# Reordering of the kernel's tail: coefficient splitting, residual matmuls, tree output and result stores across all engines

A Trainium2 kernel in raw Bass, reviewed for correctness before it was run.

## The reference

~~~python
import numpy as np
import jax
import jax.numpy as jnp
def _softmax(x, axis=-1):
    return jax.nn.softmax(x, axis=axis)
def _gelu(x):
    return jax.nn.gelu(x, approximate=True)
def _silu(x):
    return jax.nn.silu(x)
def _sigmoid(x):
    return jax.nn.sigmoid(x)
def _layernorm(x, axis=-1, eps=1e-05):
    m = jnp.mean(x, axis=axis, keepdims=True)
    v = jnp.var(x, axis=axis, keepdims=True)
    return (x - m) / jnp.sqrt(v + eps)
def _scatter_add(tgt, idx, src, axis=0):
    return tgt.at[idx].add(src)
def _segment_sum(src, seg, n):
    return jax.ops.segment_sum(src, seg, n)
kernel_name = 'mk_early_fusion_d1_tok_img768_r4_90fc40'
def setup_inputs(seed: int=0):
    np.random.seed(seed)
    _w = jnp.asarray
    def _rec_inputs():
        import jax
        import jax.numpy as jnp
        _rk = jax.random.key(seed)
        x = -0.00016672 + 0.999947 * jax.random.normal(jax.random.fold_in(_rk, 1), (8, 96, 96, 3), jnp.float32)
        txt = 0.000359596 + 1.00025 * jax.random.normal(jax.random.fold_in(_rk, 2), (8, 128, 192), jnp.float32)
        return (x, txt)
    x, txt = _rec_inputs()
    def _L0_tok_setup():
        import jax, jax.numpy as jnp
        import numpy as np
        PATCH = 16
        HIDDEN = 192
        def extract_patches(x, p):
            B, H, W, C = x.shape
            Hp, Wp = (H // p, W // p)
            x = x.reshape(B, Hp, p, Wp, p, C)
            x = x.transpose(0, 1, 3, 2, 4, 5)
            return x.reshape(B, Hp * Wp, p * p * C)
        key = jax.random.key(seed)
        k1, k2, k3, k4, k5 = jax.random.split(key, 5)
        B, H, W, C = (64, 96, 96, 3)
        num_patches = (H // PATCH) ** 2
        patch_dim = PATCH * PATCH * C
        contactMap = jax.random.normal(k1, (B, H, W, C), dtype=jnp.float32)
        W_proj = jax.random.normal(k2, (patch_dim, HIDDEN), dtype=jnp.float32) * (1.0 / np.sqrt(patch_dim))
        b_proj = jnp.zeros((HIDDEN,), dtype=jnp.float32)
        cls_token = jax.random.normal(k3, (1, 1, HIDDEN), dtype=jnp.float32) * 0.05
        pos_embedding = jax.random.normal(k4, (num_patches + 1, HIDDEN), dtype=jnp.float32) * 0.05
        return {'contactMap': contactMap, 'W_proj': W_proj, 'b_proj': b_proj, 'cls_token': cls_token, 'pos_embedding': pos_embedding}
    _L0_tok_all = _L0_tok_setup()
    _L0_tok_in = {k: v for k, v in _L0_tok_all.items() if k in ('W_proj', 'b_proj', 'cls_token', 'pos_embedding')}
    del _L0_tok_all
    def _L0_attn_setup():
        import jax, jax.numpy as jnp
        import numpy as np
        B, S, D = (2, 512, 192)
        H, STRIDE = (12, 8)
        HD = D // H
        def _stride_mask(S, stride, causal):
            i = jnp.arange(S)[:, None]
            j = jnp.arange(S)[None, :]
            strided = j % stride == 0
            if causal:
                strided = strided & (j <= i)
            return strided | (j == i) | (j == i - 1)
        key = jax.random.key(seed)
        k0, k1, k2 = jax.random.split(key, 3)
        x = jax.random.normal(k0, (B, S, D), dtype=jnp.float32)
        qkv_w = jax.random.normal(k1, (3 * D, D), dtype=jnp.float32) * 0.02
        qkv_b = jnp.zeros((3 * D,), dtype=jnp.float32)
        out_w = jax.random.normal(k2, (D, D), dtype=jnp.float32) * 0.02
        out_b = jnp.zeros((D,), dtype=jnp.float32)
        return {'x': x, 'qkv_w': qkv_w, 'qkv_b': qkv_b, 'out_w': out_w, 'out_b': out_b}
    _L0_attn_all = _L0_attn_setup()
    _L0_attn_in = {k: v for k, v in _L0_attn_all.items() if k in ('qkv_w', 'qkv_b', 'out_w', 'out_b')}
    del _L0_attn_all
    def _L0_ffn_setup():
        import jax, jax.numpy as jnp
        import numpy as np
        DEPTH = 11
        def _fff_forward(inputs, weights_in, weights_out, depth=DEPTH):
            B, S, _ = inputs.shape
            n_nodes = weights_in.shape[0]
            max_index = n_nodes - 1
            all_logits = jnp.einsum('bsd,nd->bsn', inputs, weights_in)
            def step(prev_idx, _):
                sel = jnp.clip(prev_idx, 0, max_index)
                logits = jnp.take_along_axis(all_logits, sel[..., None], axis=-1)[..., 0]
                new_idx = jnp.clip(2 * sel + 1 + (logits > 0).astype(sel.dtype), 0, max_index)
                return (new_idx, (logits, new_idx))
            idx0 = jnp.zeros((B, S), dtype=jnp.int32)
            _, (logits_seq, idx_seq) = jax.lax.scan(step, idx0, None, length=depth - 1)
            logits = jnp.concatenate([jnp.zeros((1, B, S), all_logits.dtype), logits_seq], axis=0)
            node_idx = jnp.concatenate([idx0[None], idx_seq], axis=0)
            act = jax.nn.gelu(logits, approximate=False)
            onehot = jax.nn.one_hot(node_idx, n_nodes, dtype=act.dtype)
            coeff = jnp.einsum('dbs,dbsn->bsn', act, onehot)
            return jnp.einsum('bsn,nd->bsd', coeff, weights_out)
        key = jax.random.key(seed)
        k1, k2, k3 = jax.random.split(key, 3)
        B, S, D = (4, 1024, 192)
        n_nodes = 2 * DEPTH - 1
        return {'inputs': jax.random.normal(k1, (B, S, D), dtype=jnp.float32), 'weights_in': jax.random.normal(k2, (n_nodes, D), dtype=jnp.float32), 'weights_out': jax.random.normal(k3, (n_nodes, D), dtype=jnp.float32)}
    _L0_ffn_all = _L0_ffn_setup()
    _L0_ffn_in = {k: v for k, v in _L0_ffn_all.items() if k in ('weights_in', 'weights_out')}
    del _L0_ffn_all
    return {'x': x, 'txt': txt, 'L0_tok_W_proj': _L0_tok_in['W_proj'], 'L0_tok_b_proj': _L0_tok_in['b_proj'], 'L0_tok_cls_token': _L0_tok_in['cls_token'], 'L0_tok_pos_embedding': _L0_tok_in['pos_embedding'], 'L0_attn_qkv_w': _L0_attn_in['qkv_w'], 'L0_attn_qkv_b': _L0_attn_in['qkv_b'], 'L0_attn_out_w': _L0_attn_in['out_w'], 'L0_attn_out_b': _L0_attn_in['out_b'], 'L0_ffn_weights_in': _L0_ffn_in['weights_in'], 'L0_ffn_weights_out': _L0_ffn_in['weights_out']}
def reference(x, txt, L0_tok_W_proj, L0_tok_b_proj, L0_tok_cls_token, L0_tok_pos_embedding, L0_attn_qkv_w, L0_attn_qkv_b, L0_attn_out_w, L0_attn_out_b, L0_ffn_weights_in, L0_ffn_weights_out):
    import jax
    import jax.numpy as jnp
    def _L0_tok_ref(contactMap, W_proj, b_proj, cls_token, pos_embedding):
        import jax, jax.numpy as jnp
        import numpy as np
        PATCH = 16
        HIDDEN = 192
        def extract_patches(x, p):
            B, H, W, C = x.shape
            Hp, Wp = (H // p, W // p)
            x = x.reshape(B, Hp, p, Wp, p, C)
            x = x.transpose(0, 1, 3, 2, 4, 5)
            return x.reshape(B, Hp * Wp, p * p * C)
        B = contactMap.shape[0]
        patches = extract_patches(contactMap, PATCH)
        enc = jnp.einsum('bnd,dh->bnh', patches, W_proj) + b_proj
        cls = jnp.broadcast_to(cls_token.astype(contactMap.dtype), (B, 1, enc.shape[-1]))
        enc = jnp.concatenate([cls, enc], axis=1)
        return enc + pos_embedding
    def _L0_attn_ref(x, qkv_w, qkv_b, out_w, out_b):
        import jax, jax.numpy as jnp
        import numpy as np
        B, S, D = (2, 512, 192)
        H, STRIDE = (12, 8)
        HD = D // H
        def _stride_mask(S, stride, causal):
            i = jnp.arange(S)[:, None]
            j = jnp.arange(S)[None, :]
            strided = j % stride == 0
            if causal:
                strided = strided & (j <= i)
            return strided | (j == i) | (j == i - 1)
        Bx, Sx, Dx = x.shape
        qkv = x @ qkv_w.T + qkv_b
        qkv = qkv.reshape(Bx, Sx, 3, H, HD)
        q, k, v = jnp.transpose(qkv, (2, 0, 3, 1, 4))
        scale = HD ** (-0.5)
        attn = jnp.einsum('bhid,bhjd->bhij', q, k) * scale
        mask = _stride_mask(Sx, STRIDE, True)
        attn = jnp.where(mask[None, None], attn, -jnp.inf)
        a = jax.nn.softmax(attn, axis=-1)
        a = jnp.nan_to_num(a, nan=0.0)
        out = jnp.einsum('bhij,bhjd->bhid', a, v)
        out = jnp.transpose(out, (0, 2, 1, 3)).reshape(Bx, Sx, Dx)
        return out @ out_w.T + out_b
    def _L0_ffn_ref(inputs, weights_in, weights_out):
        import jax, jax.numpy as jnp
        import numpy as np
        DEPTH = 11
        def _fff_forward(inputs, weights_in, weights_out, depth=DEPTH):
            B, S, _ = inputs.shape
            n_nodes = weights_in.shape[0]
            max_index = n_nodes - 1
            all_logits = jnp.einsum('bsd,nd->bsn', inputs, weights_in)
            def step(prev_idx, _):
                sel = jnp.clip(prev_idx, 0, max_index)
                logits = jnp.take_along_axis(all_logits, sel[..., None], axis=-1)[..., 0]
                new_idx = jnp.clip(2 * sel + 1 + (logits > 0).astype(sel.dtype), 0, max_index)
                return (new_idx, (logits, new_idx))
            idx0 = jnp.zeros((B, S), dtype=jnp.int32)
            _, (logits_seq, idx_seq) = jax.lax.scan(step, idx0, None, length=depth - 1)
            logits = jnp.concatenate([jnp.zeros((1, B, S), all_logits.dtype), logits_seq], axis=0)
            node_idx = jnp.concatenate([idx0[None], idx_seq], axis=0)
            act = jax.nn.gelu(logits, approximate=False)
            onehot = jax.nn.one_hot(node_idx, n_nodes, dtype=act.dtype)
            coeff = jnp.einsum('dbs,dbsn->bsn', act, onehot)
            return jnp.einsum('bsn,nd->bsd', coeff, weights_out)
        return _fff_forward(inputs, weights_in, weights_out)
    h = _L0_tok_ref(x, L0_tok_W_proj, L0_tok_b_proj, L0_tok_cls_token, L0_tok_pos_embedding)
    h = jnp.concatenate([h, txt], axis=1)
    h = h + _L0_attn_ref(_layernorm(h, axis=-1), L0_attn_qkv_w, L0_attn_qkv_b, L0_attn_out_w, L0_attn_out_b)
    h = h + _L0_ffn_ref(_layernorm(h, axis=-1), L0_ffn_weights_in, L0_ffn_weights_out)
    return h
_drawn_inputs = setup_inputs
def setup_inputs(seed=0):
    import zlib
    import numpy as np
    out = dict(_drawn_inputs(seed))
    spreads = {'L0_tok_b_proj': (0.0, 0.1), 'L0_attn_qkv_b': (0.0, 0.1), 'L0_attn_out_b': (0.0, 0.1)}
    factors = {}
    for name, (base, spread) in spreads.items():
        noise = np.random.default_rng([zlib.crc32(name.encode()), seed]).standard_normal(out[name].shape)
        drawn = base * np.exp(spread * noise) if base else spread * noise
        out[name] = jnp.asarray(drawn.astype(out[name].dtype))
    for name, factor in factors.items():
        out[name] = (out[name] * factor).astype(out[name].dtype)
    return out
~~~

## The kernel before

This version passed the check below.

Parts that the change does not touch are left out, as marked.

~~~python
from contextlib import ExitStack
import concourse.bass as bass
from concourse import mybir
ALU = mybir.AluOpType
ACT = mybir.ActivationFunctionType
F32 = mybir.dt.float32
BF16 = mybir.dt.bfloat16
F32R = mybir.dt.float32r
AX_X = mybir.AxisListType.X
B = 8
IMG = 37
TXT = 128
S = IMG + TXT
D = 192
H, HD = 12, 16
HALF, HH = D // 2, H // 2
KC = 6
STRIDE = 8
KT = (S + STRIDE - 1) // STRIDE
KI = (IMG + STRIDE - 1) // STRIDE
IB = 3
NODES = 21
EPS = 1e-5
SCALE = HD ** -0.5
DX = D + NODES
WX = 3 * D + NODES
SLOTS = 1 + TXT
TILES = ([("txt", b, 1) for b in range(0, 4)] + [("img", 0, 3), ("img", 3, 3), ("img", 6, 2)]
         + [("txt", b, 1) for b in range(4, 8)])
N = len(TILES)
PATCH_LOADS = [(0, 1), (1, 2), (2, 4), (4, 6)]
TEXTS = [n for n in range(N) if TILES[n][0] == "txt"]
IMAGES = [n for n in range(N) if TILES[n][0] == "img"]
TEXT_RUNS = [(0, 0, 4), (7, 4, 4)]
RUNS = [(0, 1, 2, 3), (4,), (5,), (6,), (7, 8, 9, 10)]
TURNS = [(0, 1), (2, 3), (4,), (5,), (6,), (7, 8), (9, 10)]
TAILS = [(0, 7), (7, 10), (10, 11)]
OUT_SETS = [[(0, 1), (2, 3), (4, 5), (6,)], [(7, 8)], [(9, 10)]]
ADDS = [(g, s) for g in range(len(TAILS)) for s in OUT_SETS[g]]
ADDS_ORDER = [i for i, (g, _) in enumerate(ADDS) if g] + [i for i, (g, _) in enumerate(ADDS) if g == 0]
ROW_LEVEL5 = NODES
ROW_LEVEL6 = ROW_LEVEL5 + 11
ROW_REST = ROW_LEVEL6 + 5
ROWS = ROW_REST + 1
STACK = 3 * ROWS
def rows(n):
    kind, _, count = TILES[n]
    return TXT if kind == "txt" else IMG * count
def keys(n):
    kind, _, count = TILES[n]
    return KT if kind == "txt" else KI * count
RANGES = ["x0", "x1", "im"]
PARTS = ["k0", "k1", "v0", "v1", "q0", "q1"]
def qkv(r, parts=PARTS):
    return [("qkv", r, p) for p in parts]
FRONT = (qkv("x0", ["k0", "k1"]) + [("turn", 2), ("turn", 3), ("turn", 4)] + qkv("x0", ["v0", "v1"])
         + qkv("im", ["k0", "k1", "v0", "v1"]) + [("turn", 5), ("turn", 6), ("means",)] + qkv("x0", ["q0", "q1"])
         + [("gain",)] + qkv("im", ["q0", "q1"]) + [("dots", 0)])
UNITS_AT = {
# ... lines 60 to 69 left out
UNITS = [u for u in FRONT if u[0] != "turn"] + [u for s in sorted(UNITS_AT) for u in UNITS_AT[s]]
PREPARE_AT = {1: [("qk", 0)], 2: [("qk", 1)], 4: [("spread", 4)], 5: [("spread", 5)], 6: [("spread", 6)],
              7: [("spread", 7)]}
LAG_VALUES, LAG_PROJECT = 1, 2
STEPS = N + LAG_PROJECT
VECTOR_READS = ("dots", "means")
RING = 2
# ... lines 77 to 92 left out
def build(nc, patch_in, emb_in, txt, wqkv, bqkv, wo, wo_rows_in, wout,
          ident_d, identb_d, mask_txt_d, mask_img_d, mask_end_d, head_cols_d, parts,
          out):
    with ExitStack() as ctx:
        def sb(name, shape, dt=F32):
            return ctx.enter_context(nc.sbuf_tensor(name, shape, dt))
        def sem(name):
            return ctx.enter_context(nc.semaphore(name))
# ... lines 101 to 163 left out
        bank = [ctx.enter_context(nc.psum_tensor(f"bank{i}", [128, 512], F32)) for i in range(8)]
        R = bank[0:2]
        B_SC, B_BAND, B_PT, B_PV, B_PROJ, B_FF = bank[2:8]
        B_EMB = [B_PV, B_PROJ, B_FF]
        B_LN = [B_SC, B_BAND, B_PT]
        ld_ident, ld_masks, ld_heads, ld_emb = sem("ld_ident"), sem("ld_masks"), sem("ld_heads"), sem("ld_emb")
        ld_patch = [sem(f"ld_patch{i}") for i in range(len(PATCH_LOADS))]
        ld_txt = [sem(f"ld_txt{i}") for i in range(len(TEXT_RUNS))]
        ld_wqkv, ld_wo, ld_ff = sem("ld_wqkv"), sem("ld_wo"), sem("ld_ff")
        expo_set, pads_set, small_set, ones_set = sem("expo_set"), sem("pads_set"), sem("small_set"), sem("ones_set")
        emb_done, emb_out = sem("emb_done"), sem("emb_out")
        stats1, moments1, eps1, rstd1 = sem("stats1"), sem("moments1"), sem("eps1"), sem("rstd1")
        w_hi, w_lo = sem("w_hi"), sem("w_lo")
        xn_ready, xnT_psum = sem("xn_ready"), sem("xnT_psum")
        xnT_hi, xnT_lo = sem("xnT_hi"), sem("xnT_lo")
        unit_done = sem("unit_done")
        unit_out, befores_set = sem("unit_out"), sem("befores_set")
        dots_ready, dots_added = sem("dots_ready"), sem("dots_added")
        qk_ready = {r: sem(f"qk_ready_{r}") for r in RANGES}
        spread_ready = sem("spread_ready")
        sc_psum, max_ready, sc_shifted, sc_exp = sem("sc_psum"), sem("max_ready"), sem("sc_shifted"), sem("sc_exp")
        sum_ready, inv_ready, p_ready = sem("sum_ready"), sem("inv_ready"), sem("p_ready")
        bandp_ready, pb_ready = sem("bandp_ready"), sem("pb_ready")
        p_psum, pT_ready, band_parts, band_ready = sem("p_psum"), sem("pT_ready"), sem("band_parts"), sem("band_ready")
        pv_psum, oT_ready = sem("pv_psum"), sem("oT_ready")
        proj_psum, h2_ready = sem("proj_psum"), sem("h2_ready")
        stats2, moments2, eps2, rstd2 = sem("stats2"), sem("moments2"), sem("eps2"), sem("rstd2")
        centred, average_set, dev_ready = sem("centred"), sem("average_set"), sem("dev_ready")
        gelu_ready, tree, co_ready = sem("gelu_ready"), sem("tree"), sem("co_ready")
        co_parts, co_high, co_first_high, co_first_ready = sem("co_parts"), sem("co_high"), sem("co_first_high"), sem("co_first_ready")
        kept = sem("kept")
        wout_split, wout_ready, ident_r_set = sem("wout_split"), sem("wout_ready"), sem("ident_r_set")
        coT_psum, coT_ready = sem("coT_psum"), sem("coT_ready")
        ff_psum, res_ready, stored = sem("ff_psum"), sem("res_ready"), sem("stored")
        def tokens(text, image, n):
            _, first, count = TILES[n]
            if TILES[n][0] == "txt":
                return text[:, first] if len(text.shape) == 3 else text[:, :, first]
            cols = slice(first * IMG, (first + count) * IMG)
            return image[:, cols] if len(image.shape) == 2 else image[:, :, cols]
        def turned_tokens(i, part):
            tiles = TURNS[i]
            n, b = tiles[0], B_LN[i % len(B_LN)][0:HALF, :]
            if len(tiles) == 2:
                first = TILES[n][1]
                return xnT_x[part][:, :, first:first + 2, :], b.rearrange("p (b g t) -> p g b t", b=2, g=2)
# ... lines 210 to 217 left out
        def scores(buf, n):
            k = keys(n) + 2
            return buf[0:rows(n), 0:H * k].rearrange("p (h k) -> p h k", h=H)
        def half_heads(view, half, lo, hi):
            return view[:, half * HH:(half + 1) * HH, lo:hi]
        def per_head(view, k):
            return view.unsqueeze(2).broadcast_to([view.shape[0], H, k])
        def two(view, n, cols=128):
            return view[:, 0:2 * cols].rearrange("p (g t) -> p g t", g=2)[:, :, 0:rows(n)]
        def ff_place(n):
            for tiles_of, banks in zip(OUT_SETS, ((B_SC, B_PT, B_BAND, B_FF), (B_PV,), (B_PROJ,))):
                for b, tiles in zip(banks, tiles_of):
                    if n in tiles:
                        return b, D * tiles.index(n)
        def co_banks(g):
            return (R, R[1:2], R[0:1])[g]
        def qk_operands(r, half, w):
            if r == "im":
                return qk_i[:, w, half], q_i[:, half], kv_i[:, half, 1 - w:1 - w + B * IMG]
            b = 4 * RANGES.index(r)
            return (qk_x[:, w, half, b:b + 4], q_x[:, half, b:b + 4], kv_x[:, half, b:b + 4, 1 - w:1 - w + TXT])
        def coefficient_parts(g):
            lo, hi = TAILS[g]
            return (co_stack[:, lo:hi, 0:3:2, :], co_stack[:, lo:hi, 1, :],
                    co[:, lo:hi, :].unsqueeze(2).broadcast_to([128, hi - lo, 2, ROWS]))
        def turned(g):
            return turned_before(g) + (TAILS[g][1] - TAILS[g][0] + 3) // 4
        def turned_before(g):
            return sum((hi - lo + 3) // 4 for lo, hi in TAILS[1:(g or len(TAILS))])
        block = ctx.enter_context(nc.Block())
        @block.sync
        def _(sp):
            sp.dma_start(emb_sb[:, :], emb_in).then_inc(ld_emb, 16)
            for i, (a, b) in enumerate(PATCH_LOADS):
                if i == 2:
                    sp.dma_start(wqkv_sb[:, :, :], wqkv).then_inc(ld_wqkv, 16)
                    sp.dma_start(bqkv_sb[:, :], bqkv).then_inc(ld_wqkv, 16)
                sp.dma_start(patch_sb[:, a:b, :], patch_in[:, a:b, :]).then_inc(ld_patch[i], 16)
            sp.dma_start(wo_rows[:, :, :, :], wo_rows_in).then_inc(ld_ff, 16)
            sp.dma_start(wo_sb[:, :, 0:D], wo).then_inc(ld_wo, 16)
            sp.dma_start(wout_sb[:, :], wout).then_inc(ld_wo, 16)
            sp.dma_start(parts_sb[:, :], parts).then_inc(ld_wo, 16)
            results, kept_results = 0, 0
            for i in ADDS_ORDER:
                g, tiles = ADDS[i]
                if g:
                    results += 1
                    sp.wait_ge(res_ready, results)
                else:
                    kept_results += 1
                    sp.wait_ge(kept, kept_results)
                a, m = tiles[0], rows(tiles[0])
                sp.dma_start(out[0:m, a:a + len(tiles), :], h2[0:m, a:a + len(tiles), 0:D]).then_inc(stored, 16)
            sp.wait_ge(stored, 16 * len(ADDS))
        @block.gpsimd
        def _(pool):
            nc.gpsimd.memset(expo[:, :], -0.5).then_inc(expo_set, 1)
            nc.gpsimd.memset(mv1[:, :, :], 0.0).then_inc(small_set, 1)
            nc.gpsimd.memset(mv2[:, :, :], 0.0).then_inc(small_set, 1)
            nc.gpsimd.memset(h2[:, IMAGES[0]:IMAGES[-1] + 1, D:DX], 0.0).then_inc(small_set, 1)
            nc.gpsimd.memset(co[:, :, 0:1], 0.0).then_inc(small_set, 1)
            nc.gpsimd.memset(kv_i[:, :, 0:1], 0.0).then_inc(pads_set, 1)
            nc.gpsimd.memset(average[:, :], 1.0 / D).then_inc(average_set, 1)
            pool.wait_ge(expo_set, 1)
            def inverse_deviation(rs, raised, mv, tiles, eps_sem, rstd_sem, count):
                nc.gpsimd.tensor_scalar(raised[:, tiles], mv[:, tiles, 1], EPS, None, ALU.add).then_inc(eps_sem, 1)
                pool.wait_ge(eps_sem, count)
                nc.gpsimd.tensor_tensor(rs[:, tiles], raised[:, tiles], expo[:, tiles], ALU.pow).then_inc(rstd_sem, 1)
            for i, tiles in enumerate(RUNS):
                pool.wait_ge(moments1, tiles[-1] + 1)
                inverse_deviation(rs1, dev1, mv1, slice(tiles[0], tiles[-1] + 1), eps1, rstd1, i + 1)
            pool.wait_ge(ld_ident, 16)
            nc.gpsimd.tensor_copy(ident_r[:, :], ident[:, :]).then_inc(ident_r_set, 1)
            pool.wait_ge(rstd1, len(RUNS))
            nc.gpsimd.tensor_tensor(dev1[:, :], dev1[:, :], rs1[:, :], ALU.mult).then_inc(dev_ready, 1)
            def befores():
                pool.wait_ge(unit_out, out_of_bank(("qkv", "im", "v1")))
                nc.gpsimd.tensor_copy(kv_x[:, :, :, 0], kv_i[:, :, IMG::IMG]).then_inc(befores_set, 1)
            def products(r, half):
                pool.wait_ge(unit_out, out_of_bank(("qkv", r, f"q{half}")))
                for w in range(2):
                    o, q, k = qk_operands(r, half, w)
                    nc.gpsimd.tensor_tensor(o, q, k, ALU.mult).then_inc(qk_ready[r], 1)
            def head_mask(m):
                return head_cols[:, :].unsqueeze(1).unsqueeze(3).broadcast_to([HALF, 4, HH, m])
# ... lines 303 to 321 left out
            def normalise(n):
                m, k = rows(n), keys(n)
                pool.wait_ge(inv_ready, n + 1)
                s = scores(sc[:, n % RING, :], n)
                nc.gpsimd.tensor_tensor(bandp[0:m, n].rearrange("p w h -> p h w"), s[:, :, k:k + 2],
# ... lines 327 to 338 left out
            def band_sum(n):
                pool.wait_ge(band_parts, n + 1)
                nc.gpsimd.tensor_tensor(bandv[:, n % RING, 1, :, 0:rows(n)], bandv[:, n % RING, 1, :, 0:rows(n)],
                                        bandv[:, n % RING, 0, :, 0:rows(n)], ALU.add).then_inc(band_ready, 1)
            pool.wait_ge(ld_heads, 16)
            pool.wait_ge(pads_set, 1)
            pool.wait_ge(unit_out, out_of_bank(("qkv", "x0", "v1")))
            for b in range(4):
                spread_text_keys(b)
# ... lines 348 to 351 left out
            for s in range(STEPS):
# ... lines 353 to 356 left out
                for what, i in PREPARE_AT.get(s, []):
                    if what == "spread":
                        pool.wait_ge(unit_out, out_of_bank(("qkv", "x1", "v1")))
                        spread_text_keys(i)
                        spread_image_keys(i)
                    else:
                        if i == 0:
                            pool.wait_ge(befores_set, 1)
                        products("x1", i)
                for g, (lo, hi) in enumerate(TAILS):
                    if s == hi - 1 + LAG_PROJECT:
                        pool.wait_ge(moments2, hi)
                        inverse_deviation(rs2, rs2, mv2, slice(lo, hi), eps2, rstd2, g + 1)
            pool.wait_ge(co_parts, 4)
            high, low, whole = coefficient_parts(0)
            nc.gpsimd.tensor_copy(high, whole).then_inc(co_first_high, 1)
            pool.wait_ge(co_first_high, 1)
            nc.gpsimd.tensor_tensor(low, whole[:, :, 0, :], high[:, :, 0, :], ALU.subtract).then_inc(co_first_ready, 1)
        @block.scalar
        def _(act):
            for i, (a, b, k) in enumerate(TEXT_RUNS):
                if i == 1:
                    act.dma_start(ident[:, :], ident_d).then_inc(ld_ident, 16)
                act.dma_start(h[:, a:a + k, 0:D], txt[:, b:b + k, :]).then_inc(ld_txt[i], 16)
            act.dma_start(head_cols[:, :], head_cols_d).then_inc(ld_heads, 16)
            act.dma_start(identb[:, :], identb_d).then_inc(ld_masks, 16)
            act.dma_start(mask_txt[:, :], mask_txt_d).then_inc(ld_masks, 16)
            act.dma_start(mask_img[:, :], mask_img_d).then_inc(ld_masks, 16)
            act.dma_start(mask_end[:, :], mask_end_d).then_inc(ld_masks, 16)
            def xnT_out(i):
                act.wait_ge(xnT_psum, i + 1)
                dst, src = turned_tokens(i, 0)
                nc.scalar.activation(dst, src, ACT.Copy).then_inc(xnT_hi, 1)
            def unit_evict(u):
                what = UNITS[u]
                act.wait_ge(unit_done, u + 1)
                if what[0] == "vbd":
                    _, n, count = what
# ... lines 395 to 402 left out
                if what[0] == "logits":
                    _, n, count = what
                    act.wait_ge(dev_ready, 1)
                    for i in range(count):
                        m = rows(n + i)
# ... lines 408 to 428 left out
            def exponent(n):
                act.wait_ge(sc_shifted, n + 1)
                s = sc[0:rows(n), n % RING, 0:H * (keys(n) + 2)]
                nc.scalar.activation(s, s, ACT.Exp, scale=SCALE).then_inc(sc_exp, 1)
            def repeat_band(n):
                m = rows(n)
                act.wait_ge(bandp_ready, n + 1)
                nc.scalar.activation(pb[0:m, n % RING].rearrange("p w (h f) -> p (w h) f", h=H),
                                     bandp[0:m, n].rearrange("p w h -> p (w h)").unsqueeze(2)
                                     .broadcast_to([m, 2 * H, HD]), ACT.Copy).then_inc(pb_ready, 1)
            def pT_out(n):
                k = HH * keys(n)
                act.wait_ge(p_psum, n + 1)
                nc.scalar.activation(pT[0:k, n % RING, :, 0:rows(n)], two(B_PT[0:k, :], n),
                                     ACT.Copy).then_inc(pT_ready, 1)
            def h2_out(n):
                m = rows(n)
                act.wait_ge(proj_psum, n + 1)
                if n == IMAGES[0]:
                    act.wait_ge(small_set, 4)
                nc.scalar.activation(h2[0:m, n, :], B_PROJ[0:m, 0:DX], ACT.Copy).then_inc(h2_ready, 1)
            def gelu(g):
                lo, hi = TAILS[g]
                act.wait_ge(h2_ready, hi)
                act.wait_ge(rstd2, g + 1)
                for n in range(lo, hi):
                    nc.scalar.activation(gl[:, n, :], h2[:, n, D:DX], ACT.Gelu,
                                         scale=rs2[:, n:n + 1]).then_inc(gelu_ready, 1)
            def coT_out(g):
                lo, hi = TAILS[g]
                for i, a in enumerate(range(lo, hi, 4)):
                    b = min(a + 4, hi)
                    act.wait_ge(coT_psum, turned_before(g) + i + 1)
                    nc.scalar.activation(coT[:, a:b, :].rearrange("p n t -> p (n t)"),
                                         co_banks(g)[i][0:STACK, 0:(b - a) * 128], ACT.Copy).then_inc(coT_ready, 1)
            act.wait_ge(ld_wqkv, 32)
            nc.scalar.activation(wqkv_hi[:, :, :], wqkv_sb[:, :, :], ACT.Copy).then_inc(w_hi, 1)
            for i in range(2):
                xnT_out(i)
            for i, n in enumerate(IMAGES):
                act.wait_ge(emb_done, i + 1)
                nc.scalar.activation(h[0:rows(n), n, 0:D], B_EMB[i][0:rows(n), 0:D],
                                     ACT.Copy).then_inc(emb_out, 1)
            for u in FRONT:
                if u[0] == "turn":
                    xnT_out(u[1])
                elif u[0] not in VECTOR_READS:
                    unit_evict(UNITS.index(u))
            for s in range(STEPS):
                if s < N and leading(s):
                    exponent(s)
                for u in leading(s):
                    unit_evict(UNITS.index(u))
                if 0 <= s - LAG_VALUES < N:
                    pT_out(s - LAG_VALUES)
# ... lines 484 to 487 left out
                if s < N:
                    repeat_band(s)
                for u in UNITS_AT.get(s, [])[len(leading(s)):]:
                    if u[0] not in VECTOR_READS:
                        unit_evict(UNITS.index(u))
                if s == N:
                    gelu(0)
            gelu(1)
            gelu(2)
            coT_out(1)
            coT_out(2)
            coT_out(0)
            for i, (g, tiles) in enumerate(ADDS):
                if g == 0:
                    a, k, m = tiles[0], len(tiles), rows(tiles[0])
                    b, c = ff_place(a)
                    act.wait_ge(ff_psum, ADDS_ORDER.index(i) + 1)
                    nc.scalar.activation(h2[0:m, a:a + k, 0:D], b[0:m, c:c + k * D].rearrange("p (t f) -> p t f", t=k),
                                         ACT.Copy).then_inc(kept, 1)
        @block.vector
        def _(dve):
            def moments(src, st, mv, n, stats_sem, moments_sem, count):
                m = rows(n)
                nc.vector.bn_stats(st[0:m, n, :], src[0:m, n, 0:D]).then_inc(stats_sem, 1)
                dve.wait_ge(stats_sem, count)
                nc.vector.bn_aggr(mv[0:m, n, :], st[0:m, n, :]).then_inc(moments_sem, 1)
            def xn_out(n):
                m = rows(n)
                nc.vector.tensor_scalar(xn[0:m, n, :], h[0:m, n, 0:D], mv1[0:m, n, 0:1], rs1[0:m, n:n + 1],
                                        ALU.subtract, ALU.mult).then_inc(xn_ready, 1)
            nc.vector.memset(oT[HALF:HALF + 1, :, :, :], 1.0).then_inc(ones_set, 1)
            dve.wait_ge(small_set, 4)
            def moments_of_run(i):
                if i in (0, 4):
                    dve.wait_ge(ld_txt[i // 4], 16)
                else:
                    dve.wait_ge(emb_out, i)
                for n in RUNS[i]:
# ... lines 526 to 530 left out
            def xnT_rest(i):
                dve.wait_ge(xnT_hi, i + 1)
                dst, src = turned_tokens(i, 1)
                nc.vector.tensor_tensor(dst, src, turned_tokens(i, 0)[0], ALU.subtract).then_inc(xnT_lo, 1)
            moments_of_run(0)
            normalise_run(0)
            dve.wait_ge(ld_wqkv, 32)
            dve.wait_ge(w_hi, 1)
            nc.vector.tensor_tensor(wqkv_lo[:, :, :], wqkv_sb[:, :, :], wqkv_hi[:, :, :], ALU.subtract).then_inc(w_lo, 1)
            xnT_rest(0)
            xnT_rest(1)
# ... lines 542 to 549 left out
            nc.vector.tensor_tensor(win_centred[:, :, :], wqkv_sb[:, :, 3 * D:WX],
                                    R[u % 2][0:HALF, 0:NODES].unsqueeze(1).broadcast_to([HALF, 2, NODES]),
                                    ALU.subtract).then_inc(centred, 1)
            dve.wait_ge(ld_wo, 48)
            nc.vector.tensor_copy(wout_hi[:, :], wout_sb[:, :]).then_inc(wout_split, 1)
            dve.wait_ge(wout_split, 1)
            nc.vector.tensor_tensor(wout_lo[:, :], wout_sb[:, :], wout_hi[:, :], ALU.subtract).then_inc(wout_split, 1)
            nc.vector.tensor_scalar(wout_mix[:, :], wout_hi[:, :], parts_sb[:, 0:1], None,
                                    ALU.mult).then_inc(wout_split, 1)
# ... lines 559 to 586 left out
            def shift(n):
                dve.wait_ge(max_ready, n + 1)
                nc.vector.tensor_tensor(scores(sc[:, n % RING, :], n), scores(B_SC[:, :], n),
                                        per_head(mx[0:rows(n), n, :], keys(n) + 2),
                                        ALU.subtract).then_inc(sc_shifted, 1)
            def sums(n):
                m = rows(n)
# ... lines 594 to 597 left out
            def band_products(n):
                m = rows(n)
                dve.wait_ge(p_psum, n + 1)
                p = B_BAND[0:HALF, :].rearrange("p (w g t) -> p w g t", w=2, g=2)[:, :, :, 0:m]
                nc.vector.tensor_tensor(bandv[:, n % RING, :, :, 0:m], p, values(n), ALU.mult).then_inc(band_parts, 1)
            def attended(n):
                m = rows(n)
# ... lines 605 to 622 left out
            def path(g):
                lo, hi = TAILS[g]
                k = hi - lo
                dve.wait_ge(h2_ready, hi)
                for right, compare in enumerate((ALU.is_le, ALU.is_gt)):
                    nc.vector.tensor_scalar(on[:, lo:hi, 1 + right:21:2], h2[:, lo:hi, D:D + 10], 0.0, None,
                                            compare).then_inc(tree, 1)
                    ticks[0] += 1
                dve.wait_ge(tree, ticks[0])
                def children(first, count):
                    parents = on[:, lo:hi, first:first + count].unsqueeze(3).broadcast_to([128, k, count, 2])
                    o = on[:, lo:hi, 2 * first + 1:2 * (first + count) + 1].rearrange("p t (n s) -> p t n s", s=2)
                    tick(nc.vector.tensor_tensor(o, o, parents, ALU.mult))
                children(1, 2)
                children(3, 4)
                children(7, 3)
            def coefficients(g):
                lo, hi = TAILS[g]
                k = hi - lo
                dve.wait_ge(gelu_ready, hi)
                if g == 0:
                    dve.wait_ge(small_set, 4)
                nc.vector.tensor_tensor(co[:, lo:hi, 1:21].rearrange("p t (n s) -> p t n s", s=2),
                                        on[:, lo:hi, 1:21].rearrange("p t (n s) -> p t n s", s=2),
                                        gl[:, lo:hi, 0:10].unsqueeze(3).broadcast_to([128, k, 10, 2]),
                                        ALU.mult).then_inc(co_parts, 1)
                nc.vector.tensor_tensor(co[:, lo:hi, ROW_LEVEL5:ROW_LEVEL6], on[:, lo:hi, 10:21], gl[:, lo:hi, 10:21],
                                        ALU.mult).then_inc(co_parts, 1)
                nc.vector.tensor_tensor(co[:, lo:hi, ROW_LEVEL6:ROW_REST], on[:, lo:hi, 10:15],
                                        gl[:, lo:hi, 20:21].broadcast_to([128, k, 5]),
                                        ALU.mult).then_inc(co_parts, 1)
                nc.vector.tensor_scalar(co[:, lo:hi, ROW_REST], gl[:, lo:hi, 20], 5.0, None,
                                        ALU.mult).then_inc(co_parts, 1)
                if g:
                    dve.wait_ge(co_parts, 4 * (g + 1))
                    high, low, whole = coefficient_parts(g)
                    nc.vector.tensor_copy(high, whole).then_inc(co_high, 1)
                    dve.wait_ge(co_high, g)
                    nc.vector.tensor_tensor(low, whole[:, :, 0, :], high[:, :, 0, :], ALU.subtract).then_inc(co_ready, 1)
            def results():
                for i, (g, tiles) in enumerate(ADDS):
                    if g:
                        a, k, m = tiles[0], len(tiles), rows(tiles[0])
                        b, c = ff_place(a)
                        dve.wait_ge(ff_psum, ADDS_ORDER.index(i) + 1)
                        nc.vector.tensor_tensor(h2[0:m, a:a + k, 0:D], h2[0:m, a:a + k, 0:D],
                                                b[0:m, c:c + k * D].rearrange("p (t f) -> p t f", t=k),
                                                ALU.add).then_inc(res_ready, 1)
            sum_dots(0)
            for s in range(N):
                add_dots(s)
                if s >= 3:
                    statistics_after(s - 3)
                maxima(s)
# ... lines 677 to 685 left out
                    attended(s - LAG_VALUES)
            statistics_after(N - 3)
            moments_after(N - 3)
            path(0)
            band_products(N - 1)
            statistics_after(N - 2)
            moments_after(N - 2)
            attended(N - 1)
            path(1)
            statistics_after(N - 1)
            moments_after(N - 1)
            path(2)
            for g in range(len(TAILS)):
                coefficients(g)
            results()
        @block.tensor
        def _(pe):
            def xn_transposes(i):
                if i >= len(B_LN):
                    pe.wait_ge(xnT_lo, i - len(B_LN) + 1)
                for j, n in enumerate(TURNS[i]):
                    m = rows(n)
                    pe.wait_ge(xn_ready, n + 1)
                    o = two(B_LN[i % len(B_LN)][0:HALF, 256 * j:256 * j + 256], n)
                    for half in range(2):
                        last = nc.tensor.transpose(o[:, half, :], xn[0:m, n, half * HALF:(half + 1) * HALF],
                                                   ident[0:m, 0:m])
                last.then_inc(xnT_psum, 1)
            def unit(u):
# ... lines 715 to 722 left out
                if what[0] == "qkv":
                    _, r, p = what
                    part = "qkv".index(p[0]) * 2 + int(p[1])
                    pe.wait_ge(xnT_lo, {"x0": 2, "im": 5, "x1": 7}[r])
                    cols = slice(part * HALF, (part + 1) * HALF)
                    if p == "v1":
                        cols = slice(part * HALF, WX)
                    dst = o[0:cols.stop - cols.start, 0:B * IMG] if r == "im" else o[0:cols.stop - cols.start, :]
                    products = [(half, w, x) for half in range(2)
                                for w, x in ((wqkv_hi, 0), (wqkv_hi, 1), (wqkv_lo, 0))]
# ... lines 733 to 829 left out
            def turn_probabilities(n):
# ... lines 831 to 833 left out
                if n:
                    pe.wait_ge(pT_ready, n)
                    pe.wait_ge(band_parts, n)
                for half in range(2):
                    nc.tensor.transpose(two(B_PT[0:HH * k, :], n)[:, half, :], ps[0:m, n % RING, half, 0:HH * k],
# ... lines 839 to 845 left out
            def weigh_values(n):
                k = HH * keys(n)
                pe.wait_ge(pT_ready, n + 1)
                pe.wait_ge(unit_out, out_of_bank(vbd_unit(n)))
                if n:
                    pe.wait_ge(oT_ready, n)
                for half in range(2):
                    last = nc.tensor.matmul(two(B_PV[0:HALF, :], n)[:, half, :], vbd[0:k, n, half, :],
                                            pT[0:k, n % RING, half, 0:rows(n)], start=True, stop=True)
                last.then_inc(pv_psum, 1)
            def project(n):
# ... lines 857 to 859 left out
                pe.wait_ge(unit_out, out_of_bank(logits_unit(n)))
                nc.tensor.matmul(B_PROJ[0:m, 0:DX], ident[0:m, 0:m], h[0:m, n, :], start=True, stop=False)
                pe.wait_ge(oT_ready, n + 1)
                for half in range(2):
                    kk = HALF + 1 if half == 0 else HALF
                    last = nc.tensor.matmul(B_PROJ[0:m, 0:DX], oT[0:kk, n % RING, half, 0:m], wo_sb[0:kk, half, :],
                                            start=False, stop=(half == 1))
                last.then_inc(proj_psum, 1)
            def turn_coefficients(g):
                lo, hi = TAILS[g]
                if g:
                    pe.wait_ge(co_ready, g)
                else:
                    pe.wait_ge(co_first_ready, 1)
                    pe.wait_ge(coT_ready, turned_before(0))
                for i, a in enumerate(range(lo, hi, 4)):
                    for n in range(a, min(a + 4, hi)):
                        last = nc.tensor.matmul(co_banks(g)[i][0:STACK, (n - a) * 128:(n - a + 1) * 128],
                                                co_stack[:, n].rearrange("p s r -> p (s r)"), ident_r[:, :],
                                                start=True, stop=True)
                    last.then_inc(coT_psum, 1)
            def residuals():
                for n in range(*TAILS[0]):
                    b, c = ff_place(n)
                    nc.tensor.matmul(b[0:rows(n), c:c + D], ident[0:rows(n), 0:rows(n)], h2[0:rows(n), n, 0:D],
                                     start=True, stop=False, skip_group_check=True)
            def tree_output(g):
                pe.wait_ge(coT_ready, turned(g))
                for tiles in OUT_SETS[g]:
                    for n in tiles:
                        b, c = ff_place(n)
                        last = nc.tensor.matmul(b[0:rows(n), c:c + D], coT[:, n, 0:rows(n)], wout_stack[:, :],
                                                start=(g > 0), stop=True, skip_group_check=True)
                    last.then_inc(ff_psum, 1)
            pe.wait_ge(ld_masks, 64)
            for s in range(STEPS):
                if s < N:
                    make_scores(s)
                for u in leading(s):
                    unit(UNITS.index(u))
                if 0 <= s - LAG_VALUES < N:
                    turn_probabilities(s - LAG_VALUES)
                if s == N + 1:
                    pe.wait_ge(pT_ready, N)
                    pe.wait_ge(band_parts, N)
                    residuals()
                if 0 <= s - LAG_PROJECT < N:
                    if s == LAG_PROJECT:
                        pe.wait_ge(ld_wo, 48)
                        pe.wait_ge(ones_set, 1)
                    project(s - LAG_PROJECT)
                if 0 <= s - LAG_VALUES < N:
                    weigh_values(s - LAG_VALUES)
                for u in UNITS_AT.get(s, [])[len(leading(s)):]:
                    unit(UNITS.index(u))
            pe.wait_ge(ident_r_set, 1)
            pe.wait_ge(wout_ready, 1)
            turn_coefficients(1)
            turn_coefficients(2)
            pe.wait_ge(oT_ready, N)
            pe.wait_ge(h2_ready, N)
            tree_output(1)
            tree_output(2)
            turn_coefficients(0)
            tree_output(0)
def _constants(np, bf16):
    masked = -1e30
    def score_mask(positions, key_positions):
        m = np.zeros((len(positions), H, len(key_positions) + 2), np.float32)
        for r, (b, i) in enumerate(positions):
            for c, (kb, j) in enumerate(key_positions):
                if kb != b or j > i:
                    m[r, :, c] = masked
            if i % STRIDE == 0:
                m[r, :, -2] = masked
            if i == 0 or (i - 1) % STRIDE == 0:
                m[r, :, -1] = masked
        return m.reshape(len(positions), -1).astype(bf16)
    def image(count):
        return ([(b, i) for b in range(count) for i in range(IMG)],
# ... lines 940 to 949 left out
def kernel(x, txt, L0_tok_W_proj, L0_tok_b_proj, L0_tok_cls_token, L0_tok_pos_embedding,
# ... lines 951 to 969 left out
    arrays = {
# ... lines 971 to 981 left out
        "wout": np.tile(np.concatenate([np.asarray(L0_ffn_weights_out)]
# ... lines 983 to 987 left out
    aps = [nc.dram_tensor(name, a.shape, mybir.dt.from_np(a.dtype), kind="ExternalInput").ap()
           for name, a in arrays.items()]
    aps.append(nc.dram_tensor("out", (128, N, D), F32, kind="ExternalOutput").ap())
# ... lines 991 to 1000 left out
~~~

## The change

The change starts the feed-forward tail of the first seven tiles as early as possible. The high/low split of their coefficients moves from GpSimd to Vector, interleaved with the last tiles' statistics, and group 0 is turned and multiplied before groups 1 and 2. The residual matmuls move behind the other work of the attention loop, and only the first tile in each bank opens the accumulation. Semaphores and the store order become plain 0, 1, 2 sequences, so `ADDS_ORDER`, `co_first_high` and `co_first_ready` go away.

~~~diff
--- before.py
+++ after.py
@@ -36,9 +36,8 @@
 TURNS = [(0, 1), (2, 3), (4,), (5,), (6,), (7, 8), (9, 10)]
 TAILS = [(0, 7), (7, 10), (10, 11)]
 OUT_SETS = [[(0, 1), (2, 3), (4, 5), (6,)], [(7, 8)], [(9, 10)]]
 ADDS = [(g, s) for g in range(len(TAILS)) for s in OUT_SETS[g]]
-ADDS_ORDER = [i for i, (g, _) in enumerate(ADDS) if g] + [i for i, (g, _) in enumerate(ADDS) if g == 0]
 ROW_LEVEL5 = NODES
 ROW_LEVEL6 = ROW_LEVEL5 + 11
 ROW_REST = ROW_LEVEL6 + 5
 ROWS = ROW_REST + 1
@@ -189,9 +188,9 @@
         proj_psum, h2_ready = sem("proj_psum"), sem("h2_ready")
         stats2, moments2, eps2, rstd2 = sem("stats2"), sem("moments2"), sem("eps2"), sem("rstd2")
         centred, average_set, dev_ready = sem("centred"), sem("average_set"), sem("dev_ready")
         gelu_ready, tree, co_ready = sem("gelu_ready"), sem("tree"), sem("co_ready")
-        co_parts, co_high, co_first_high, co_first_ready = sem("co_parts"), sem("co_high"), sem("co_first_high"), sem("co_first_ready")
+        co_parts, co_high = sem("co_parts"), sem("co_high")
         kept = sem("kept")
         wout_split, wout_ready, ident_r_set = sem("wout_split"), sem("wout_ready"), sem("ident_r_set")
         coT_psum, coT_ready = sem("coT_psum"), sem("coT_ready")
         ff_psum, res_ready, stored = sem("ff_psum"), sem("res_ready"), sem("stored")
@@ -240,11 +239,9 @@
             lo, hi = TAILS[g]
             return (co_stack[:, lo:hi, 0:3:2, :], co_stack[:, lo:hi, 1, :],
                     co[:, lo:hi, :].unsqueeze(2).broadcast_to([128, hi - lo, 2, ROWS]))
         def turned(g):
-            return turned_before(g) + (TAILS[g][1] - TAILS[g][0] + 3) // 4
-        def turned_before(g):
-            return sum((hi - lo + 3) // 4 for lo, hi in TAILS[1:(g or len(TAILS))])
+            return sum((hi - lo + 3) // 4 for lo, hi in TAILS[:g + 1])
         block = ctx.enter_context(nc.Block())
         @block.sync
         def _(sp):
             sp.dma_start(emb_sb[:, :], emb_in).then_inc(ld_emb, 16)
@@ -257,10 +254,9 @@
             sp.dma_start(wo_sb[:, :, 0:D], wo).then_inc(ld_wo, 16)
             sp.dma_start(wout_sb[:, :], wout).then_inc(ld_wo, 16)
             sp.dma_start(parts_sb[:, :], parts).then_inc(ld_wo, 16)
             results, kept_results = 0, 0
-            for i in ADDS_ORDER:
-                g, tiles = ADDS[i]
+            for g, tiles in ADDS:
                 if g:
                     results += 1
                     sp.wait_ge(res_ready, results)
                 else:
@@ -366,13 +362,8 @@
                 for g, (lo, hi) in enumerate(TAILS):
                     if s == hi - 1 + LAG_PROJECT:
                         pool.wait_ge(moments2, hi)
                         inverse_deviation(rs2, rs2, mv2, slice(lo, hi), eps2, rstd2, g + 1)
-            pool.wait_ge(co_parts, 4)
-            high, low, whole = coefficient_parts(0)
-            nc.gpsimd.tensor_copy(high, whole).then_inc(co_first_high, 1)
-            pool.wait_ge(co_first_high, 1)
-            nc.gpsimd.tensor_tensor(low, whole[:, :, 0, :], high[:, :, 0, :], ALU.subtract).then_inc(co_first_ready, 1)
         @block.scalar
         def _(act):
             for i, (a, b, k) in enumerate(TEXT_RUNS):
                 if i == 1:
@@ -457,9 +448,9 @@
             def coT_out(g):
                 lo, hi = TAILS[g]
                 for i, a in enumerate(range(lo, hi, 4)):
                     b = min(a + 4, hi)
-                    act.wait_ge(coT_psum, turned_before(g) + i + 1)
+                    act.wait_ge(coT_psum, turned(g - 1) + i + 1)
                     nc.scalar.activation(coT[:, a:b, :].rearrange("p n t -> p (n t)"),
                                          co_banks(g)[i][0:STACK, 0:(b - a) * 128], ACT.Copy).then_inc(coT_ready, 1)
             act.wait_ge(ld_wqkv, 32)
             nc.scalar.activation(wqkv_hi[:, :, :], wqkv_sb[:, :, :], ACT.Copy).then_inc(w_hi, 1)
@@ -493,16 +484,15 @@
                 if s == N:
                     gelu(0)
             gelu(1)
             gelu(2)
-            coT_out(1)
-            coT_out(2)
-            coT_out(0)
+            for g in range(len(TAILS)):
+                coT_out(g)
             for i, (g, tiles) in enumerate(ADDS):
                 if g == 0:
                     a, k, m = tiles[0], len(tiles), rows(tiles[0])
                     b, c = ff_place(a)
-                    act.wait_ge(ff_psum, ADDS_ORDER.index(i) + 1)
+                    act.wait_ge(ff_psum, i + 1)
                     nc.scalar.activation(h2[0:m, a:a + k, 0:D], b[0:m, c:c + k * D].rearrange("p (t f) -> p t f", t=k),
                                          ACT.Copy).then_inc(kept, 1)
         @block.vector
         def _(dve):
@@ -652,20 +642,22 @@
                                         gl[:, lo:hi, 20:21].broadcast_to([128, k, 5]),
                                         ALU.mult).then_inc(co_parts, 1)
                 nc.vector.tensor_scalar(co[:, lo:hi, ROW_REST], gl[:, lo:hi, 20], 5.0, None,
                                         ALU.mult).then_inc(co_parts, 1)
-                if g:
-                    dve.wait_ge(co_parts, 4 * (g + 1))
-                    high, low, whole = coefficient_parts(g)
-                    nc.vector.tensor_copy(high, whole).then_inc(co_high, 1)
-                    dve.wait_ge(co_high, g)
-                    nc.vector.tensor_tensor(low, whole[:, :, 0, :], high[:, :, 0, :], ALU.subtract).then_inc(co_ready, 1)
+            def high_parts(g):
+                high, _, whole = coefficient_parts(g)
+                dve.wait_ge(co_parts, 4 * (g + 1))
+                nc.vector.tensor_copy(high, whole).then_inc(co_high, 1)
+            def low_parts(g):
+                high, low, whole = coefficient_parts(g)
+                dve.wait_ge(co_high, g + 1)
+                nc.vector.tensor_tensor(low, whole[:, :, 0, :], high[:, :, 0, :], ALU.subtract).then_inc(co_ready, 1)
             def results():
                 for i, (g, tiles) in enumerate(ADDS):
                     if g:
                         a, k, m = tiles[0], len(tiles), rows(tiles[0])
                         b, c = ff_place(a)
-                        dve.wait_ge(ff_psum, ADDS_ORDER.index(i) + 1)
+                        dve.wait_ge(ff_psum, i + 1)
                         nc.vector.tensor_tensor(h2[0:m, a:a + k, 0:D], h2[0:m, a:a + k, 0:D],
                                                 b[0:m, c:c + k * D].rearrange("p (t f) -> p t f", t=k),
                                                 ALU.add).then_inc(res_ready, 1)
             sum_dots(0)
@@ -691,13 +683,18 @@
             statistics_after(N - 2)
             moments_after(N - 2)
             attended(N - 1)
             path(1)
+            coefficients(0)
             statistics_after(N - 1)
+            high_parts(0)
             moments_after(N - 1)
+            low_parts(0)
             path(2)
-            for g in range(len(TAILS)):
+            for g in (1, 2):
                 coefficients(g)
+                high_parts(g)
+                low_parts(g)
             results()
         @block.tensor
         def _(pe):
             def xn_transposes(i):
@@ -866,13 +863,11 @@
                                             start=False, stop=(half == 1))
                 last.then_inc(proj_psum, 1)
             def turn_coefficients(g):
                 lo, hi = TAILS[g]
+                pe.wait_ge(co_ready, g + 1)
                 if g:
-                    pe.wait_ge(co_ready, g)
-                else:
-                    pe.wait_ge(co_first_ready, 1)
-                    pe.wait_ge(coT_ready, turned_before(0))
+                    pe.wait_ge(coT_ready, turned(g - 1))
                 for i, a in enumerate(range(lo, hi, 4)):
                     for n in range(a, min(a + 4, hi)):
                         last = nc.tensor.matmul(co_banks(g)[i][0:STACK, (n - a) * 128:(n - a + 1) * 128],
                                                 co_stack[:, n].rearrange("p s r -> p (s r)"), ident_r[:, :],
@@ -881,9 +876,9 @@
             def residuals():
                 for n in range(*TAILS[0]):
                     b, c = ff_place(n)
                     nc.tensor.matmul(b[0:rows(n), c:c + D], ident[0:rows(n), 0:rows(n)], h2[0:rows(n), n, 0:D],
-                                     start=True, stop=False, skip_group_check=True)
+                                     start=(c == 0), stop=False, skip_group_check=True)
             def tree_output(g):
                 pe.wait_ge(coT_ready, turned(g))
                 for tiles in OUT_SETS[g]:
                     for n in tiles:
@@ -898,12 +893,8 @@
                 for u in leading(s):
                     unit(UNITS.index(u))
                 if 0 <= s - LAG_VALUES < N:
                     turn_probabilities(s - LAG_VALUES)
-                if s == N + 1:
-                    pe.wait_ge(pT_ready, N)
-                    pe.wait_ge(band_parts, N)
-                    residuals()
                 if 0 <= s - LAG_PROJECT < N:
                     if s == LAG_PROJECT:
                         pe.wait_ge(ld_wo, 48)
                         pe.wait_ge(ones_set, 1)
@@ -911,18 +902,21 @@
                 if 0 <= s - LAG_VALUES < N:
                     weigh_values(s - LAG_VALUES)
                 for u in UNITS_AT.get(s, [])[len(leading(s)):]:
                     unit(UNITS.index(u))
+                pe.wait_ge(pT_ready, N)
+                pe.wait_ge(band_parts, N)
+                residuals()
             pe.wait_ge(ident_r_set, 1)
             pe.wait_ge(wout_ready, 1)
+            turn_coefficients(0)
             turn_coefficients(1)
+            tree_output(0)
             turn_coefficients(2)
             pe.wait_ge(oT_ready, N)
             pe.wait_ge(h2_ready, N)
             tree_output(1)
             tree_output(2)
-            turn_coefficients(0)
-            tree_output(0)
 def _constants(np, bf16):
     masked = -1e30
     def score_mask(positions, key_positions):
         m = np.zeros((len(positions), H, len(key_positions) + 2), np.float32)
~~~

## The check

The check is the build for the chip, then a run in the instruction-level simulator with its race detector on. The run must end, and the outputs must be finite and agree with the reference within bounds. The ways it can end:

A. it passes
B. a data race: two accesses to the same memory (SBUF, PSUM or DRAM) that nothing orders, a PSUM bank conflict among them
C. a semaphore race: a wait that different increments can meet, or an increment or clear that is not ordered with a wait and can change what the wait sees
D. deadlock or hang: instructions wait on each other for ever, whether the build finds the cycle, the simulator stops, or the run times out
E. NaN or inf turns up in an output or on the way
F. wrong values: finite, but they differ from the reference by more than the check allows
G. a read of memory that was never written or still holds another tile's data, or an access out of bounds
H. the build refuses the kernel: no space, an operand or instruction that the hardware rules do not allow, or a check of the builder such as low-precision accumulation
I. the chip stops the program with an error

## The review, before the run

**Tensor queue: the moved residuals (least trust).** The old code guarded the residuals with `if s == N + 1:`. The new lines `pe.wait_ge(pT_ready, N)`, `pe.wait_ge(band_parts, N)` and `residuals()` have no guard. They are indented like `for u in UNITS_AT.get(s, [])[len(leading(s)):]:`, which makes them part of the body of `for s in range(STEPS):`. The next line at the outer level is `pe.wait_ge(ident_r_set, 1)`. They therefore run on all 13 trips (N = 11, `STEPS` = 13), starting with s = 0.

Trip s = 0 goes as follows:
- PE runs `make_scores(0)` and the units of step 0.
- `turn_probabilities` and `weigh_values` need `0 <= s - 1`, and `project` needs `0 <= s - 2`, so all three are skipped.
- PE then waits for `pT_ready >= 11`.

The only shown increment of `pT_ready` is in `pT_out(n)` on Scalar, one per tile. It follows `act.wait_ge(p_psum, n + 1)`. `p_psum` follows the probability transposes, which PE first issues in trip s = 1. At the wait `pT_ready` is 0 and nothing can raise it.

`band_parts` is circular in the same way, because `band_products` begins with `dve.wait_ge(p_psum, n + 1)`. Scalar stops at `pT_out(0)`. Vector stops on scores or probabilities that PE never produces. GpSimd and Sync wait behind them. No other engine can break the cycle.

**Residuals, data side.** If the block ran once after the loop, `h2` of tiles 0 to 6 would be written by then. `B_SC`, `B_PT` and `B_BAND` would be drained, given the two waits. As placed, a trip before the last would also overwrite live score banks, but the wait stops PE first.

**`start=(c == 0)`.** Tiles 0/1, 2/3 and 4/5 share a bank at columns 0 and 192. On the chip, the first tile's start clears the bits of the whole bank over its quadrants. The second tile then finds clear bits and overwrites, and `tree_output(0)` with `start=False` adds to both. The Trainium skill's PSUM page describes this idiom for groups with disjoint columns. The paired tiles have equal row counts (128/128, 128/128, 111/111), so the same quadrants are covered. The old form, with a start on both tiles, passed, so how the simulator clears bits leaves some doubt. That doubt lies behind the wait.

**Coefficient counts, safe.** `co_parts` rises by 4 per group in the order 0, 1, 2, against waits of 4, 8 and 12. `co_high` and `co_ready` rise by 1 per group, against g + 1.

**`coT` counts, safe.** `turned(-1)` = 0, then `turned` = 2, 3, 4. Scalar's waits are 1, 2, 3, 4, and PE writes groups in the order 0, 1, 2. Group 1 reuses `R[1]` only after `coT_ready >= 2`. Group 2 reuses `R[0]` after `coT_ready >= 3`.

**Vector order, safe.** `coefficients(0)` needs `gelu_ready >= 7`, which comes from `gelu(0)` at s = N on Scalar. That needs `rstd2 >= 1`, which GpSimd raises at step 8. `path(1)` needs `h2_ready >= 10`, and `project(9)` does not depend on the moved Vector work. This part adds no cycle.

**Output counts, safe.** `ff_psum` rises in the order of `ADDS`, four times for group 0 and then once for each of groups 1 and 2. The waits `i + 1` match. Sync counts `kept` to 4 and `res_ready` to 2, and expects `16 * len(ADDS)` on `stored`.

**Removed names, safe.** No shown line still uses `ADDS_ORDER`, `turned_before`, `co_first_high` or `co_first_ready`.

**Shapes and dtypes.** The operands of the split are unchanged. Only the engine changes, and the same two Vector instructions already served groups 1 and 2.

Chances: A 2%, B 1%, C 1%, D 93%, E 0.5%, F 1%, G 0.5%, H 0.8%, I 0.2%.

Forecast: D

## The result

The version deadlocked.

~~~text
DeadlockException: Deadlock detected!
simulate(): machine quiescent with 12 timeline(s) still parked — deadlock:
  core 0 I-1073: parked on SemWait { wait: SyncWait { sync_type: semaphore, id: 148, ant_name: Some("pT_ready"), wait_mode: sem_ge_imm, wait_value: Some(11), wait_reg: None }, receive_overhead_ns: 12 }
  core 0 I-131: parked on SemWait { wait: SyncWait { sync_type: semaphore, id: 149, ant_name: Some("band_parts"), wait_mode: sem_ge_imm, wait_value: Some(1), wait_reg: None }, receive_overhead_ns: 35 }
  core 0 I-133: parked on DeviceAcquire { device: Engine { engine: Pool, component: WAIT_STAGE }, role: OTHER, parts: DeviceParts { mask: 65535, mode: 0 } }
  core 0 I-134: parked on DeviceAcquire { device: Engine { engine: Pool, component: WAIT_STAGE }, role: OTHER, parts: DeviceParts { mask: 65535, mode: 0 } }
  core 0 I-136: parked on DeviceAcquire { device: Engine { engine: Pool, component: WAIT_STAGE }, role: OTHER, parts: DeviceParts { mask: 65535, mode: 0 } }
  core 0 I-291: parked on SemWait { wait: SyncWait { sync_type: semaphore, id: 140, ant_name: Some("sc_shifted"), wait_mode: sem_ge_imm, wait_value: Some(2), wait_reg: None }, receive_overhead_ns: 8 }
  core 0 I-293: parked on DeviceAcquire { device: Engine { engine: Activation, component: WAIT_STAGE }, role: OTHER, parts: DeviceParts { mask: 65535, mode: 0 } }
  core 0 I-295: parked on DeviceAcquire { device: Engine { engine: Activation, component: WAIT_STAGE }, role: OTHER, parts: DeviceParts { mask: 65535, mode: 0 } }
  core 0 I-297: parked on DeviceAcquire { device: Engine { engine: Activation, component: WAIT_STAGE }, role: OTHER, parts: DeviceParts { mask: 65535, mode: 0 } }
  core 0 I-299: parked on DeviceAcquire { device: Engine { engine: Activation, component: WAIT_STAGE }, role: OTHER, parts: DeviceParts { mask: 65535, mode: 0 } }
  core 0 I-557: parked on SemWait { wait: SyncWait { sync_type: semaphore, id: 138, ant_name: Some("sc_psum"), wait_mode: sem_ge_imm, wait_value: Some(2), wait_reg: None }, receive_overhead_ns: 11 }
  core 0 I-64: parked on SemWait { wait: SyncWait { sync_type: semaphore, id: 167, ant_name: Some("kept"), wait_mode: sem_ge_imm, wait_value: Some(1), wait_reg: None }, receive_overhead_ns: 0 }
  Core 0: ACT waits for DVE, DVE waits for PE, PE waits for ACT.
  Core 0: ACT is stuck at I-291 (Activation, kernel.py:423): sc_shifted (Sem140) is 1 and must be >= 2. DVE I-562 (TensorTensor, kernel.py:579) would add 1, but comes 3 instructions after I-557, where DVE is stuck; 9 more instructions would add to it.
[cut]
~~~

## The repair

A later version passed the same check. Against the failing version:

~~~diff
--- before.py
+++ after.py
@@ -897,21 +897,21 @@
                 if 0 <= s - LAG_PROJECT < N:
                     if s == LAG_PROJECT:
                         pe.wait_ge(ld_wo, 48)
                         pe.wait_ge(ones_set, 1)
                     project(s - LAG_PROJECT)
                 if 0 <= s - LAG_VALUES < N:
                     weigh_values(s - LAG_VALUES)
                 for u in UNITS_AT.get(s, [])[len(leading(s)):]:
                     unit(UNITS.index(u))
-                pe.wait_ge(pT_ready, N)
-                pe.wait_ge(band_parts, N)
-                residuals()
+            pe.wait_ge(pT_ready, N)
+            pe.wait_ge(band_parts, N)
+            residuals()
             pe.wait_ge(ident_r_set, 1)
             pe.wait_ge(wout_ready, 1)
             turn_coefficients(0)
             turn_coefficients(1)
             tree_output(0)
             turn_coefficients(2)
             pe.wait_ge(oT_ready, N)
             pe.wait_ge(h2_ready, N)
             tree_output(1)
~~~

## Why

**The fault.** These three lines stand in the body of PE's `for s in range(STEPS):` loop, with no condition on s:

- `pe.wait_ge(pT_ready, N)`
- `pe.wait_ge(band_parts, N)`
- `residuals()`

In the earlier version they sat under `if s == N + 1:` and ran in one trip only. After the change they run in all 13 trips (N = 11, `STEPS` = 13), so PE first meets them at the end of trip s = 0.

**What PE has done by then.** In trip 0 PE calls `make_scores(0)` and the units of that step. `turn_probabilities` and `weigh_values` need `0 <= s - LAG_VALUES`, and `project` needs `0 <= s - LAG_PROJECT`, so all three are skipped. PE then waits for `pT_ready` to reach 11. The only shown increment is in `pT_out`, one per tile. It follows `act.wait_ge(p_psum, n + 1)`, for transposes that PE first issues in trip 1. `pT_ready` is 0 at this wait.

**The cycle in the tool's message**, each waiter against the code that would release it:

- PE is parked on `ant_name: Some("pT_ready"), wait_mode: sem_ge_imm, wait_value: Some(11)`. `make_scores(1)` opens trip 1, behind that wait.
- Vector is parked at I-557 on `sc_psum`, which must reach 2. That is the second tile's scores, from `make_scores(1)`. The increment itself is in lines left out.
- Scalar is parked at I-291 because "sc_shifted (Sem140) is 1 and must be >= 2". That is the wait in `exponent(1)`. Vector's `shift(1)` would raise it, and the tool places I-562 three instructions after I-557.
- `pT_out(0)`, the first increment PE needs, belongs to Scalar's trip 1 and was not reached.

Hence "ACT waits for DVE, DVE waits for PE, PE waits for ACT." `weigh_values(10)` also waits for `pT_ready` at 11, but only in trip 11. With `sc_psum` still below 2, PE cannot be there, so the parked wait is the moved one.

GpSimd (`band_parts` at 1) and Sync (`kept` at 1) are parked behind the cycle and are not part of it. The second moved wait could not have been met in trip 0 either: GpSimd's wait shows `band_parts` still at 0.

**The repair.** It moves the three lines out by one level and changes nothing else. They now run once, after trip 12. By then PE has issued the transposes of all eleven tiles, which `pT_out` needs. Vector's last `band_products(N - 1)` does not need anything PE issues after the loop.

This is a cure and not a silencing: both waits keep their values and still guard `B_SC`, `B_PT` and `B_BAND`, which `residuals()` writes. `band_parts` at 11 also covers the read of `h2`, because Vector runs `path(0)`, with its wait for `h2_ready` at 7, before that last `band_products`.

**What had no part in it.** These stand unchanged in the version that passed:

- `start=(c == 0)`;
- the split moved to Vector;
- the new order of groups in `turn_coefficients` and `tree_output`;
- the renumbered semaphores.

**Not settled.** Restoring a guard such as `if s == STEPS - 1:` inside the loop should work as well; not run. What `residuals()` would have done to live score banks in early trips, had the waits let PE through, was never reached; not run.

## On a chip

The fault would hang a chip too: each engine runs its own instruction stream and meets the others only through semaphores, and no increment could ever release PE's wait. This rests on the code and on the Trainium skill's "Debugging Trainium Hangs" page, which lists unsatisfiable semaphore waits as a cause of hangs; no chip run is shown.

## The review in hindsight

The review was right, and the step that decided it was reading the indentation: "They are indented like `for u in UNITS_AT.get(s, [])[len(leading(s)):]:`, which makes them part of the body of `for s in range(STEPS):`." It then walked trip 0, found `pT_ready` at 0 against a wait for 11, and saw that the first increment needs PE's own trip 1.

One detail was wrong: "Scalar stops at `pT_out(0)`." The tool shows Scalar earlier in the same trip, in `exponent(1)`, waiting for `sc_shifted` to reach 2. The printed Scalar loop puts `exponent(s)` ahead of `pT_out(s - LAG_VALUES)` when `s < N` and `leading(s)` is not empty. The definition of `leading` is left out, so the stop could have been given only as one of the two. The cycle that the tool reports therefore runs through Vector and the second tile's scores, which the review touched only with "scores or probabilities that PE never produces". The verdict does not depend on this.

The doubt about `start=(c == 0)` is answered by the later version, which passed with that line unchanged.

## What to carry to other kernels

When a block with waits is moved out of a guard such as `if s == N + 1:`, check its indentation and walk the first trip of the loop that now holds it. A wait for a final count inside a loop is met on the first trip only if all the increments can happen without work that stands behind it in the waiter's queue; here 11 increments were wanted and the first already needed PE's own trip 1. For each such wait, find the engine that increments the semaphore and ask whether it needs work that stands later in the waiter's own queue.
